# Transformer decoder layer with attention over a context and mixture-of-experts feed-forward

A Trainium2 kernel in raw Bass, and a series of changes to it. Each change is traced through the code, then its result is given.

The kernel runs one instruction stream per engine, ordered by counting semaphores. The context attention is a software pipeline over batches: in each phase of 24 steps, stage A normalises and projects one batch's context, B prepares values and the score shift, C does scores and weighted values, and D finishes the output, with two slots `[s]` for most buffers. Fills of the single work bank `wk` alternate between pe and its readers through `w_filled` and `w_read`. sp loads context tiles and rearranges keys, queries and the maximum row by DMA, and pool normalises and places queries. After the phases, pairs of experts are loaded, their weights split into two fp16 parts, and their outputs summed in PSUM banks 4 to 7.

## The inputs

The reference program's inputs, by name, type and shape:

~~~text
x: float32 [16, 100, 128]
ctx_1024: float32 [16, 1444, 128]
L0_attn_Wh: float32 [128, 128]
L0_attn_bh: float32 [128]
L0_attn_Wq: float32 [128, 128]
L0_attn_bq: float32 [128]
L0_attn_Wk: float32 [128, 128]
L0_attn_bk: float32 [128]
L0_attn_Wv: float32 [128, 128]
L0_attn_bv: float32 [128]
L0_attn_beta: float32 [128]
L0_attn_ln_w: float32 [128]
L0_attn_ln_b: float32 [128]
L0_attn_Wo: float32 [128, 128]
L0_attn_bo: float32 [128]
L0_xattn_qln_g: float32 [128]
L0_xattn_qln_b: float32 [128]
L0_xattn_kvln_g: float32 [128]
L0_xattn_kvln_b: float32 [128]
L0_xattn_Wq: float32 [128, 128]
L0_xattn_Wk: float32 [128, 128]
L0_xattn_Wv: float32 [128, 128]
L0_xattn_Wg: float32 [128, 128]
L0_xattn_bg: float32 [128]
L0_xattn_Wo: float32 [128, 128]
L0_ffn_Wr: float32 [128, 8]
L0_ffn_Wg: float32 [8, 128, 512]
L0_ffn_Wu: float32 [8, 128, 512]
L0_ffn_Wd: float32 [8, 512, 128]
~~~

## The kernel

This version passes the check below. Parts that the changes do not touch are left out, as marked.

~~~python
from contextlib import ExitStack
import concourse.bass as bass
from concourse import mybir
ALU = mybir.AluOpType
ACT = mybir.ActivationFunctionType
AXL = mybir.AxisListType
F32 = mybir.dt.float32
F16 = mybir.dt.float16
P = 128
BANK = 512
EPS = 1e-5
STEPS = 24
MX_PER_STEP = 2
MX_EARLY = 6
FILLS = {1: "Y0", 2: "V0", 3: "V1", 4: "G0", 5: "V2", 6: "O0", 12: "T0", 13: "T1", 14: "T2",
         15: "K0", 16: "K1", 17: "K2", 18: "K3", 20: "M0"}
STAGE_OF = {"T": "A", "K": "A", "V": "B", "M": "B", "Y": "D", "G": "D", "O": "D"}
AHEAD = {"A": 2, "B": 1, "C": 0, "D": -1}
def stages(p, batches):
    return "".join(x for x in "ABCD" if 0 <= p + AHEAD[x] < batches)
def fills_of(has):
    return [FILLS[u] for u in sorted(FILLS) if STAGE_OF[FILLS[u][0]] in has]
def fills_before(p, batches):
    return sum(len(fills_of(stages(q, batches))) for q in range(-2, p))
def mx_units(u, has, units):
    late = MX_EARLY + MX_PER_STEP * u
    early = MX_EARLY - MX_PER_STEP * (STEPS - u)
    found = [(1, late + i) for i in range(MX_PER_STEP) if "B" in has and late + i < units]
    found += [(2, early + i) for i in range(MX_PER_STEP) if "A" in has and early + i >= 0]
    return found
def wait_past(eng, semaphore, value):
    if not isinstance(value, int) or value > 0:
        eng.wait_ge(semaphore, value)
class Ring:
    def __init__(self, psum, filled, read, order):
        self.psum, self.filled_sem, self.read, self.n = psum, filled, read, len(read)
        self.at = {key: i for i, key in enumerate(order)}
    def bank(self, *key):
        return self.psum[:, self.at[key] % self.n, :]
    def start(self, pe, *key):
        i = self.at[key]
        if i >= self.n:
            pe.wait_ge(self.read[i % self.n], i // self.n)
        return self.bank(*key)
    def filled(self, eng, *key):
        eng.wait_ge(self.filled_sem, self.at[key] + 1)
        return self.bank(*key)
    def reader(self, *key):
        return self.read[self.at[key] % self.n]
    def taken(self, eng, *key):
        i = self.at[key]
        eng.wait_ge(self.read[i % self.n], i // self.n + 1)
def decoder_layer(nc, t, out, comb_dram):
    B, N, D = t["x"].shape
    S = t["ctx_1024"].shape[1]
    H, DH = 16, 8
    E = t["L0_ffn_Wr"].shape[1]
    HID = t["L0_ffn_Wg"].shape[2]
    TOK = B * N
    KT = -(-S // P)
    LAST = S - (KT - 1) * P
    GR = 4
    HG = H // GR
    GW = HG * N
    QW = H * N
    RT = -(-QW // P)
    LASTR = QW - (RT - 1) * P
    CH = 3
    CHW = [S // CH + (1 if c < S % CH else 0) for c in range(CH)]
    CHO = [sum(CHW[:c]) for c in range(CH)]
    UNITS = RT * CH
    KC = 4
    KCW = S // KC
    TB = 4
    TW = TOK // TB
    BPB = B // TB
    HC = HID // P
    UPE = TB * HC
    VW = DH + 1
    SCALE = float(DH) ** -0.5
    DEPTH_SCALE = 12 ** -0.5
    NF = len(fills_of("ABCD"))
    assert D == P and STEPS == 2 * KT and KC * KCW == S and B % 2 == 0 and GW <= BANK
    def later(batch, k):
        return batch[0] + (batch[1] + k) // 2, (batch[1] + k) % 2
    def num(batch):
        return 2 * batch[0] + batch[1]
    def unit_slot(s, unit):
        return (UNITS * s + unit) % 2
    def w_at(name, n):
        stage = STAGE_OF[name[0]]
        p = n - AHEAD[stage]
        if isinstance(n, int):
            return fills_before(p, B) + fills_of(stages(p, B)).index(name)
        return NF * p + (fills_before(1, B) - NF + fills_of("ABCD").index(name))
    def phases(eng, phase):
        for p in (-2, -1, 0, 1):
            phase((p // 2, p % 2), stages(p, B))
        with eng.Fori(1, (B - 2) // 2) as j:
            for s in range(2):
                phase((j, s), "ABCD")
        for p in (B - 2, B - 1, B):
            phase((p // 2, p % 2), stages(p, B))
    def widen(ap, n, width):
        return ap.unsqueeze(2).to_broadcast([n, ap.shape[1], width])
    def repeat(ap, n, k):
        return ap.unsqueeze(1).to_broadcast([n, k, ap.shape[1]])
    with ExitStack() as ctx:
        def sb(name, shape, dt=F32, stack=ctx):
            return stack.enter_context(nc.sbuf_tensor(name, shape, dt))
        def sem(name):
            return ctx.enter_context(nc.semaphore(name))
        PS = ctx.enter_context(nc.psum_tensor("PS", [P, 8, BANK], F32))
# ... lines 114 to 142 left out
        GATE = sb("GATE", [N, B, P])
# ... lines 144 to 168 left out
        XT = sb("XT", [P, TOK], stack=early)
        QT = sb("QT", [P, TOK], stack=early)
        KVH = sb("KVH", [N, B, 3 * P], stack=early)
        R = sb("R", [P, 6, P + H], stack=early)
        DEN = sb("DEN", [N, B, H], stack=early)
# ... lines 174 to 178 left out
        LG = sb("LG", [N, B, E], stack=late)
        RK = [sb(f"RK{i}", [N, B, E, E], stack=late) for i in range(2)]
# ... lines 181 to 195 left out
        OT = sb("OT", [P, TOK], stack=late)
# ... lines 197 to 242 left out
        loads += [(Wr[:, :], t["L0_ffn_Wr"])]
        WEIGHTS = 16 * len(loads)
        @block.sync
        def _(sp):
            sp.dma_start(X2[:, :, :], t["x"].rearrange("b n d -> n b d")).then_inc(x_in, 16)
            for dst, src in loads:
                sp.dma_start(dst, src).then_inc(weights_in, 16)
            def load_context(batch):
                n, s = num(batch), batch[1]
                wait_past(sp, ctx_normed, n - 1)
                src = t["ctx_1024"]
                src = src[n] if isinstance(n, int) else src[bass.ds(n, 1)].rearrange("o s d -> (o s) d")
                sp.dma_start(ct[s][:, 0:KT - 1, :],
                             src[0:(KT - 1) * P, :].rearrange("(p t) d -> p t d", p=P)).then_inc(ctx_in[s], 16)
                sp.dma_start(ct[s][0:LAST, KT - 1, :], src[(KT - 1) * P:S, :]).then_inc(ctx_in[s], 16)
            sp.wait_ge(zeros_done, 1)
            load_context((0, 0))
            load_context((0, 1))
            for k in range(TB):
                pre.taken(sp, "Q", k)
            for k, part in enumerate((qhi, qlo, qhi)):
                for g in range(GR):
                    sp.dma_start(qrows[32 * k:32 * k + 32, g, :], part[32 * g:32 * g + 32, :]).then_inc(qrows_in, 16)
            def phase(batch, has):
                if "B" in has:
                    n, s = num(later(batch, 1)), later(batch, 1)[1]
                    sp.wait_ge(qs_done, n + 1)
                    for k, part in enumerate((khi, khi, klo)):
                        for g in range(GR):
                            sp.dma_start(ks[s][32 * k:32 * k + 32, g, :], part[s][32 * g:32 * g + 32, :])\
                              .then_inc(ks_in[s], 16)
                if "A" in has and not (isinstance(batch[0], int) and batch[0] < 0):
                    load_context(later(batch, 2))
                if "B" in has:
                    sp.wait_ge(w_read, w_at("M0", n) + 1)
                    for r in range(RT):
                        sp.dma_start(qs[s][96:97, P * r:P * r + P], mrow[r:r + 1, :]).then_inc(mrow_in[s], 16)
            phases(sp, phase)
            def load_expert(pair, s):
                e = 2 * pair + s
                if not isinstance(pair, int) or pair > 0:
                    sp.wait_ge(d_done, UPE * (e - 1))
                for i, w in enumerate(("Wg", "Wu")):
                    src = t["L0_ffn_" + w]
                    src = src[e] if isinstance(e, int) else src[bass.ds(e, 1)].rearrange("o c h -> (o c) h")
                    sp.dma_start(wst[s][:, i, :], src).then_inc(wst_in[s], 16)
                src = t["L0_ffn_Wd"]
                src = src[e] if isinstance(e, int) else src[bass.ds(e, 1)].rearrange("o h c -> (o h) c")
                sp.dma_start(wd[s][:, :, :], src.rearrange("(k p) c -> p k c", p=P)).then_inc(wd_in[s], 16)
            def load_comb(pair, s):
                e = 2 * pair + s
                if not isinstance(pair, int) or pair > 0:
                    sp.wait_ge(xe_done, e - 1)
                src = comb_dram[e:e + 1, :] if isinstance(e, int) else comb_dram[bass.ds(e, 1), :]
                sp.dma_start(cb[s][:, :], src.to_broadcast([P, TOK])).then_inc(cb_in[s], 16)
            sp.wait_ge(x2_done, 1)
            for s in range(2):
                load_expert(0, s)
            for k in range(TB):
                post.taken(sp, "cT", k)
            sp.dma_start(comb_dram, combT[:, :]).then_inc(comb_stored, 16)
            sp.wait_ge(comb_stored, 16)
            for s in range(2):
                load_comb(0, s)
            with sp.Fori(1, E // 2) as j:
                for s in range(2):
                    load_comb(j, s)
                    load_expert(j, s)
            sp.wait_ge(y_done, 1)
            sp.dma_start(out.rearrange("b n d -> n b d"), X2[:, :, :]).then_inc(stored, 16)
            sp.wait_ge(stored, 16)
        def moments(pool, stat, small, n, k):
            r = [small[0:n, i, 0:k] for i in range(8)]
# ... lines 316 to 330 left out
        def _(pool):
# ... lines 332 to 343 left out
            pool.drain()
            nc.gpsimd.affine_select(out=headmask[:, :], in_=headmask[:, :], compare_op=ALU.is_ge, fill=0.0,
                                    base=DH - 1, pattern=[[DH, H]], channel_multiplier=-1)
            for k in range(1 - P // H, P // H):
                nc.gpsimd.affine_select(out=kvmask[:, 0:P], in_=kvmask[:, 0:P], compare_op=ALU.not_equal, fill=1.0,
                                        base=-H * k, pattern=[[-1, P]], channel_multiplier=1)
                pool.drain()
            nc.gpsimd.tensor_copy(kvmask[:, P:P + H], kvmask[:, 0:H])
            for k in range(3):
                pool.drain()
                nc.gpsimd.tensor_copy(stackmask[32 * k:32 * k + 32, :], headmask[0:32, 0:HG])
            pool.drain()
            nc.gpsimd.memset(ones[:, :], 1.0).then_inc(consts_done, 1)
            def token_moments(count):
                pool.wait_ge(tok_stats, count)
                moments(pool, tstat, tsm, N, B).then_inc(tok_scale, 1)
            def norm_context(batch):
                n, s = num(batch), batch[1]
                pool.wait_ge(ctx_stats, n + 1)
                moments(pool, cstat[s], csm, P, KT)
                pool.drain()
                nc.gpsimd.tensor_tensor(ct[s][:, :, :], ct[s][:, :, :], widen(csm[:, 0, :], P, P), ALU.subtract)
                pool.drain()
                if not isinstance(n, int) or n > 0:
                    pool.wait_ge(w_filled, w_at("T2", n - 1) + 1)
                nc.gpsimd.tensor_tensor(xn[:, :, :], ct[s][:, :, :], widen(csm[:, 1, :], P, P), ALU.mult)\
                  .then_inc(ctx_normed, 1)
            def place_queries(batch):
                n, s = num(batch), batch[1]
                wait_past(pool, mx_filled, UNITS * (n - 1))
                src = qhi[:, n * N:n * N + N] if isinstance(n, int) else qhi[:, bass.ds(n * N, N)]
                nc.gpsimd.tensor_tensor(qbd[s][:, :, :], repeat(src, P, H), widen(headmask[:, :], P, N), ALU.mult)\
                  .then_inc(qbd_done, 1)
            for count in (1, 2):
                token_moments(count)
            for k in range(TB):
                pre.taken(pool, "Q", k)
            def phase(batch, has):
                if "B" in has:
                    n, s = num(later(batch, 1)), later(batch, 1)[1]
                    if isinstance(n, int) and n == 0:
                        pool.wait_ge(qrows_in, 16 * 3 * GR)
                    wait_past(pool, scored, STEPS * (n - 1))
                    pool.wait_ge(w_read, w_at("K3", n) + 1)
                    for g in range(GR):
                        src = qrows[:, g, n * N:n * N + N] if isinstance(n, int) else qrows[:, g, bass.ds(n * N, N)]
                        last = nc.gpsimd.tensor_tensor(
                            qs[s][0:96, g * GW:g * GW + GW].rearrange("p (h q) -> p h q", h=HG),
                            repeat(src, 96, HG), widen(stackmask[:, :], 96, N), ALU.mult)
                    last.then_inc(qs_done, 1)
                if "D" in has:
                    n = num(later(batch, -1))
                    pool.wait_ge(w_read, w_at("Y0", n) + 1)
                    nc.gpsimd.tensor_tensor(y[:, :], y[:, :], vrow[:, :], ALU.add)
                    pool.drain()
                    if isinstance(n, int) and n == 0:
                        pool.wait_ge(gate_done, 1)
                    gate = GATE[:, n, :] if isinstance(n, int) else GATE[:, bass.ds(n, 1), :].rearrange("p o d -> p (o d)")
                    nc.gpsimd.tensor_tensor(y[:, :], y[:, :], gate, ALU.mult).then_inc(y_gated, 1)
                if "A" in has:
                    norm_context(later(batch, 2))
                    place_queries(later(batch, 2))
            phases(pool, phase)
            token_moments(3)
            def split(pair, s):
                pool.wait_ge(wst_in[s], 32 * (pair + 1))
                if not isinstance(pair, int) or pair > 0:
                    pool.wait_ge(d_done, UPE * (2 * pair + s - 1))
                pool.wait_ge(whi_done, 2 * pair + s + 1)
                nc.gpsimd.tensor_tensor(wlo[s][:, :, :], wst[s][:, :, :], whi[s][:, :, :], ALU.subtract)\
                  .then_inc(w_split, 1)
            for s in range(2):
                split(0, s)
            with pool.Fori(1, E // 2) as j:
                for s in range(2):
                    split(j, s)
            token_moments(4)
        @block.scalar
        def _(act):
            act.wait_ge(weights_in, WEIGHTS)
            for k in range(TB):
                src = pre.filled(act, "xT", k)
                nc.scalar.activation(XT[:, TW * k:TW * k + TW], src[:, 0:TW], ACT.Copy).then_inc(pre.reader("xT", k), 1)
            for k in range(TB):
                src = pre.filled(act, "qT", k)
# ... lines 429 to 449 left out
            for k in range(TB):
                src = pre.filled(act, "Q", k)
                nc.scalar.activation(qhi[:, TW * k:TW * k + TW], src[:, 0:TW], ACT.Copy).then_inc(qhi_done, 1)
            for k in range(TB):
                pre.taken(act, "gate", k)
            nc.scalar.activation(GATE[:, :, :], GATE[:, :, :], ACT.Sigmoid).then_inc(gate_done, 1)
            pre.taken(act, "bias")
            def read_work(name, batch):
                n, s = num(batch), batch[1]
                kind, k = name[0], int(name[1])
                act.wait_ge(w_filled, w_at(name, n) + 1)
                if kind == "T":
                    w = min(4 * P, S - 4 * P * k)
                    nc.scalar.activation(xnT[s][:, 4 * P * k:4 * P * k + w], wk[:, 0:w], ACT.Copy).then_inc(w_read, 1)
                if kind == "K":
                    if k == 0:
                        wait_past(act, mx_filled, UNITS * (n - 1))
                        if not isinstance(batch[0], int) or batch[0] > 0:
                            act.wait_ge(ks_in[s], 16 * 3 * GR * batch[0])
                    nc.scalar.activation(khi[s][:, KCW * k:KCW * k + KCW], wk[:, 0:KCW], ACT.Identity,
                                         bias=kbias[:, 0:1]).then_inc(khi_done, 1)
                if kind == "V":
                    if k == 0:
                        wait_past(act, pv_done, STEPS * (n - 1))
                    full = min(4, KT - 1 - 4 * k)
                    dst = vs[s][:, 4 * k * H:(4 * k + full) * H, 0:DH]
                    ins = nc.scalar.activation(dst, wk[:, 0:full * P].rearrange("p (h d) -> p h d", d=DH), ACT.Copy)
                    if full < 4:
                        ins = nc.scalar.activation(vs[s][0:LAST, (KT - 1) * H:KT * H, 0:DH],
                                                   wk[0:LAST, full * P:full * P + P].rearrange("p (h d) -> p h d", d=DH),
                                                   ACT.Copy)
                    ins.then_inc(w_read, 1)
                if kind == "G":
                    nc.scalar.activation(yT[:, :], wk[:, 0:N], ACT.Copy).then_inc(w_read, 1)
            def phase(batch, has):
                for u in range(STEPS):
                    if "C" in has:
                        n, h, w = num(batch), u % 2, P if u // 2 < KT - 1 else LAST
                        act.wait_ge(scored, STEPS * n + u + 1)
                        wait_past(act, pv_done, STEPS * n + u - 1)
                        nc.scalar.activation(pr[h][0:w, :, :, :].rearrange("p g h q -> p g (h q)"), score[h][0:w],
                                             ACT.Exp, scale=SCALE).then_inc(exp_done, 1)
                    name = FILLS.get(u)
                    if name and name[0] in "TKVG" and STAGE_OF[name[0]] in has:
                        read_work(name, later(batch, AHEAD[STAGE_OF[name[0]]]))
# ... lines 495 to 497 left out
            for k in range(TB):
                src = post.filled(act, "x2T", k)
                nc.scalar.activation(X2T[:, TW * k:TW * k + TW], src[:, 0:TW], ACT.Copy)
                nc.scalar.activation(x2hi[:, TW * k:TW * k + TW], src[:, 0:TW], ACT.Copy).then_inc(x2hi_done, 1)
            act.wait_ge(logits_less_max, 1)
            nc.scalar.activation(ex[:, :, :], ex[:, :, :], ACT.Exp).then_inc(exped, 1)
            for k in range(TB):
                src = post.filled(act, "cT", k)
                nc.scalar.activation(combT[:, TW * k:TW * k + TW], src[0:E, 0:TW], ACT.Copy)\
                  .then_inc(post.reader("cT", k), 1)
            def expert(pair, s):
                e = 2 * pair + s
                if not isinstance(pair, int) or pair > 0:
                    act.wait_ge(d_done, UPE * (e - 1))
                act.wait_ge(wst_in[s], 32 * (pair + 1))
                nc.scalar.activation(whi[s][:, :, :], wst[s][:, :, :], ACT.Copy).then_inc(whi_done, 1)
                act.wait_ge(xe_done, e + 1)
                nc.scalar.activation(xehi[s][:, :], xe[:, :], ACT.Copy).then_inc(xehi_done, 1)
                for i in range(UPE):
                    act.wait_ge(gu_filled, UPE * e + i + 1)
                    if not isinstance(pair, int) or pair > 0 or UPE * s + i >= 2:
                        act.wait_ge(h_done, UPE * e + i - 1)
                    nc.scalar.activation(sg[i % 2][:, :], PS[:, 2 * (i % 2), 0:TW], ACT.Silu).then_inc(silu_done, 1)
# ... lines 521 to 529 left out
        def _(dve):
# ... lines 531 to 540 left out
            def token_norm(src, dst, count):
                for b in range(B):
                    last = nc.vector.bn_stats(tstat[:, b, :], src[:, b, :])
                last.then_inc(tok_stats, 1)
                dve.wait_ge(tok_scale, count)
                nc.vector.tensor_tensor(dst[:, :, :], src[:, :, :], widen(tsm[:, 0, :], N, P), ALU.subtract)
                dve.drain()
                return nc.vector.tensor_tensor(dst[:, :, :], dst[:, :, :], widen(tsm[:, 1, :], N, P), ALU.mult)
# ... lines 549 to 589 left out
            dve.drain()
            nc.vector.tensor_tensor(GATE[:, :, :], GATE[:, :, :], KVH[:, :, 2 * P:3 * P], ALU.mult).then_inc(attn_done, 1)
            for k in range(TB):
                src = pre.filled(dve, "o", k)
                blk = slice(BPB * k, BPB * k + BPB)
                nc.vector.tensor_tensor(GATE[:, blk, :], src[0:N, :].rearrange("p (b c) -> p b c", b=BPB),
                                        repeat(arow["bo"][:, :], N, BPB), ALU.add).then_inc(pre.reader("o", k), 1)
                dve.drain()
                if k == 0:
# ... lines 599 to 613 left out
            for k in range(TB):
                src = pre.filled(dve, "gate", k)
                nc.vector.tensor_tensor(GATE[:, BPB * k:BPB * k + BPB, :], src[0:N, :].rearrange("p (b c) -> p b c", b=BPB),
                                        repeat(xrow["bg"][:, :], N, BPB), ALU.add).then_inc(pre.reader("gate", k), 1)
            def context_stats(batch, tiles):
                n, s = num(batch), batch[1]
                for k in tiles:
                    if k == 0:
                        dve.wait_ge(ctx_in[s], 32 * (batch[0] + 1))
                    w = P if k < KT - 1 else LAST
                    ins = nc.vector.bn_stats(cstat[s][0:w, k, :], ct[s][0:w, k, :])
                    if k == KT - 1:
                        ins.then_inc(ctx_stats, 1)
            def read_work(name, batch):
                n, s = num(batch), batch[1]
                kind, k = name[0], int(name[1])
                dve.wait_ge(w_filled, w_at(name, n) + 1)
                if kind == "K":
                    dve.wait_ge(khi_done, KC * n + k + 1)
                    cols = slice(KCW * k, KCW * k + KCW)
                    nc.vector.scalar_tensor_tensor(klo[s][:, cols], wk[:, 0:KCW], kbias[:, 0:1], khi[s][:, cols],
                                                   ALU.add, ALU.subtract).then_inc(w_read, 1)
                if kind == "M":
                    nc.vector.tensor_scalar(mrow[:, :], wk[0:RT, 0:P], -1.0, None, ALU.mult).then_inc(w_read, 1)
                if kind == "Y":
                    blocks = wk[0:N, :].rearrange("p (h g c i) -> p g h c i", h=2, g=2, c=HG)
                    for g in range(2):
                        nc.vector.reciprocal(rden[:, g::2, :], blocks[:, g, :, :, VW * g + DH])
                    dve.drain()
                    yv = y[:, :].rearrange("p (h g c d) -> p g h c d", h=2, g=2, c=HG)
                    for h in range(2):
                        for g in range(2):
                            ins = nc.vector.tensor_tensor(
                                yv[:, g, h], blocks[:, g, h, :, VW * g:VW * g + DH],
                                widen(rden[:, 2 * h + g, :], N, DH), ALU.mult)
                    ins.then_inc(w_read, 1)
                if kind == "O":
                    at = (slice(n, n + 1) if isinstance(n, int) else bass.ds(n, 1))
                    nc.vector.tensor_tensor(X2[:, at, :].rearrange("p o d -> p (o d)"), wk[0:N, 0:P],
                                            X1[:, at, :].rearrange("p o d -> p (o d)"), ALU.add).then_inc(w_read, 1)
            def phase(batch, has):
                for u in range(STEPS):
                    if u == 0 and "D" in has:
                        n = num(later(batch, -1))
                        dve.wait_ge(pv_done, STEPS * (n + 1))
                        if not isinstance(n, int) or n > 0:
                            dve.wait_ge(w_filled, w_at("Y0", n - 1) + 1)
                        nc.vector.tensor_copy(pvs[:, :], pvp).then_inc(pv_copied, 1)
                    name = FILLS.get(u)
                    if name and name[0] in "YO" and STAGE_OF[name[0]] in has:
                        read_work(name, later(batch, AHEAD[STAGE_OF[name[0]]]))
                    for ahead, unit in mx_units(u, has, UNITS):
                        n = num(later(batch, ahead))
                        rt, c = unit // CH, unit % CH
                        w = P if rt < RT - 1 else LASTR
                        dve.wait_ge(mx_filled, UNITS * n + unit + 1)
                        nc.vector.reduce_max(mxs[0:w, rt, c:c + 1], mxp[unit_slot(later(batch, ahead)[1], unit)][0:w, 0:CHW[c]], AXL.X)\
                          .then_inc(mx_reduced, 1)
                        if unit == UNITS - 1:
                            dve.drain()
                            nc.vector.reduce_max(mx[:, :], mxs[:, :, :], AXL.X).then_inc(max_done, 1)
                    if "A" in has and 1 <= u < 1 + KT // 2:
                        context_stats(later(batch, 2), (2 * u - 2, 2 * u - 1))
                    if name and name[0] in "KM" and STAGE_OF[name[0]] in has:
                        read_work(name, later(batch, AHEAD[STAGE_OF[name[0]]]))
            phases(dve, phase)
            dve.drain()
            token_norm(X2, X2, 3).then_inc(x2_done, 1)
            for k in range(TB):
                src = post.filled(dve, "x2T", k)
                dve.wait_ge(x2hi_done, k + 1)
                cols = slice(TW * k, TW * k + TW)
                nc.vector.tensor_tensor(x2lo[:, cols], src[:, 0:TW], x2hi[:, cols], ALU.subtract)\
                  .then_inc(post.reader("x2T", k), 1)
            nc.vector.memset(zero[:, :], 0.0)
# ... lines 689 to 715 left out
            dve.drain()
            nc.vector.tensor_tensor(ex[:, :, :], ex[:, :, :], widen(rsm[:, 1, :], N, E), ALU.mult).then_inc(comb_done, 1)
            def scale_tokens(pair, s):
                e = 2 * pair + s
                dve.wait_ge(cb_in[s], 16 * (pair + 1))
                if not isinstance(pair, int) or pair > 0:
                    dve.wait_ge(d_done, UPE * (e - 1))
                nc.vector.tensor_tensor(xe[:, :], X2T[:, :], cb[s][:, :], ALU.mult).then_inc(xe_done, 1)
                dve.wait_ge(xehi_done, e + 1)
                nc.vector.tensor_tensor(xelo[s][:, :], xe[:, :], xehi[s][:, :], ALU.subtract).then_inc(xelo_done, 1)
            def expert(pair, s):
                e = 2 * pair + s
                scale_tokens(pair, s)
                for i in range(UPE):
                    dve.wait_ge(silu_done, UPE * e + i + 1)
                    if not isinstance(pair, int) or pair > 0 or UPE * s + i >= 2:
                        dve.wait_ge(d_done, UPE * e + i - 1)
                    nc.vector.tensor_tensor(hh[i % 2][:, :], sg[i % 2][:, :], PS[:, 2 * (i % 2) + 1, 0:TW], ALU.mult)\
                      .then_inc(h_done, 1)
# ... lines 735 to 748 left out
        def _(pe):
            def transpose_tokens(ring, name, src):
                for k in range(TB):
                    dst = ring.start(pe, name, k)
                    for i in range(BPB):
                        last = nc.tensor.transpose(dst[:, N * i:N * i + N], src[:, BPB * k + i, :], ident[0:N, 0:N])
                    last.then_inc(ring.filled_sem, 1)
            def project(ring, name, rhs):
                for k in range(TB):
                    dst = ring.start(pe, name, k)
                    for i in range(BPB):
                        b = BPB * k + i
                        last = nc.tensor.matmul(dst[0:N, P * i:P * i + P], XT[:, N * b:N * b + N], rhs, start=True, stop=True)
                    last.then_inc(ring.filled_sem, 1)
# ... lines 763 to 780 left out
            for b in range(B):
                nc.tensor.matmul(pre.start(pe, "kvh", b)[0:N, 0:3 * P], XT[:, N * b:N * b + N], aWkvh[:, :],
                                 start=True, stop=True).then_inc(pre.filled_sem, 1)
            for k in range(TB):
                pre.taken(pe, "qT", k)
# ... lines 786 to 806 left out
            for k in range(TB):
                pre.taken(pe, "qnT", k)
                nc.tensor.matmul(pre.start(pe, "Q", k)[:, 0:TW], xWT[:, 0, :], XT[:, TW * k:TW * k + TW],
                                 start=True, stop=True).then_inc(pre.filled_sem, 1)
            project(pre, "gate", xWT[:, 3, :])
            for k in range(TB):
# ... lines 813 to 816 left out
            def fill_work(name, batch):
                n, s = num(batch), batch[1]
                kind, k = name[0], int(name[1])
                wait_past(pe, w_read, w_at(name, n))
                if kind == "T":
                    if k == 0:
                        pe.wait_ge(ctx_normed, n + 1)
                    for i in range(4 * k, min(4 * k + 4, KT)):
                        w = P if i < KT - 1 else LAST
# ... lines 826 to 843 left out
                if kind == "O":
                    pe.wait_ge(w_read, w_at("G0", n) + 1)
                    last = nc.tensor.matmul(wk[0:N, 0:P], yT[:, :], xWT[:, 4, :], start=True, stop=True)
                last.then_inc(w_filled, 1)
            def max_unit(batch, unit):
                n, s = num(batch), batch[1]
                rt, c = unit // CH, unit % CH
                w = P if rt < RT - 1 else LASTR
                if unit == 0:
                    pe.wait_ge(qbd_done, n + 1)
                    pe.wait_ge(khi_done, KC * (n + 1))
                wait_past(pe, mx_reduced, UNITS * n + unit - 1)
                rows = qbd[s][:, :, :].rearrange("p h q -> p (h q)")[:, P * rt:P * rt + w]
                nc.tensor.matmul(mxp[unit_slot(s, unit)][0:w, 0:CHW[c]], rows, khi[s][:, CHO[c]:CHO[c] + CHW[c]],
                                 start=True, stop=True).then_inc(mx_filled, 1)
            def score_step(batch, u):
                n, s = num(batch), batch[1]
                kt, h = u // 2, u % 2
                w = P if kt < KT - 1 else LAST
                if u == 0:
                    pe.wait_ge(ks_in[s], 16 * 3 * GR * (batch[0] + 1))
                    pe.wait_ge(qs_done, n + 1)
                    pe.wait_ge(mrow_in[s], 16 * RT * (batch[0] + 1))
                wait_past(pe, exp_done, STEPS * n + u - 1)
                for g in range(2):
                    group = 2 * h + g
                    last = nc.tensor.matmul(score[h][0:w, g, :], ks[s][:, group, P * kt:P * kt + w],
                                            qs[s][:, GW * group:GW * group + GW], start=True, stop=True)
                last.then_inc(scored, 1)
            def value_step(batch, u):
                n, s = num(batch), batch[1]
                kt, h = u // 2, u % 2
                if u == 0:
                    wait_past(pe, pv_copied, n)
                    pe.wait_ge(w_read, w_at("V2", n) + 1)
                pe.wait_ge(exp_done, STEPS * n + u + 1)
                for c in range(HG):
                    place = kt * H + 2 * (HG * h + c)
# ... lines 882 to 885 left out
                last.then_inc(pv_done, 1)
            def phase(batch, has):
                for u in range(STEPS):
                    if "C" in has:
                        score_step(batch, u)
                    name = FILLS.get(u)
                    if name and STAGE_OF[name[0]] in has:
                        fill_work(name, later(batch, AHEAD[STAGE_OF[name[0]]]))
                    for ahead, unit in mx_units(u, has, UNITS):
                        max_unit(later(batch, ahead), unit)
                    if "C" in has and u > 0:
                        value_step(batch, u - 1)
                if "C" in has:
                    value_step(batch, STEPS - 1)
# ... lines 900 to 908 left out
            pe.wait_ge(comb_done, 1)
            for k in range(TB):
                dst = post.start(pe, "cT", k)
                for i in range(BPB):
                    last = nc.tensor.transpose(dst[0:E, N * i:N * i + N], ex[:, BPB * k + i, :], ident[0:N, 0:N])
                last.then_inc(post.filled_sem, 1)
            for k in range(TB):
                post.taken(pe, "cT", k)
            for k in range(TB):
                nc.tensor.matmul(PS[:, 4 + k, 0:TW], zero[:, :], x2hi[:, TW * k:TW * k + TW], start=True, stop=True)
            def expert(pair, s):
                e = 2 * pair + s
                pe.wait_ge(w_split, e + 1)
                pe.wait_ge(xelo_done, e + 1)
                pe.wait_ge(wd_in[s], 16 * (pair + 1))
                def up(i):
                    tb, c = i // HC, i % HC
                    cols, hid = slice(TW * tb, TW * tb + TW), slice(P * c, P * c + P)
                    if not isinstance(pair, int) or pair > 0 or UPE * s + i >= 2:
                        pe.wait_ge(h_done, UPE * e + i - 1)
                    for m, (hi, lo) in enumerate(((x2hi, x2lo), (xehi[s], xelo[s]))):
                        dst = PS[:, 2 * (i % 2) + m, 0:TW]
                        nc.tensor.matmul(dst, whi[s][:, m, hid], hi[:, cols], start=True, stop=False)
                        nc.tensor.matmul(dst, whi[s][:, m, hid], lo[:, cols], start=False, stop=False)
                        last = nc.tensor.matmul(dst, wlo[s][:, m, hid], hi[:, cols], start=False, stop=True)
                    last.then_inc(gu_filled, 1)
                def down(i):
                    tb, c = i // HC, i % HC
                    pe.wait_ge(h_done, UPE * e + i + 1)
                    nc.tensor.matmul(PS[:, 4 + tb, 0:TW], wd[s][:, c, :], hh[i % 2][:, :], start=False, stop=True,
                                     skip_group_check=True).then_inc(d_done, 1)
                for i in range(UPE):
                    up(i)
                    if i:
                        down(i - 1)
                down(UPE - 1)
            expert(0, 0)
            expert(0, 1)
            with pe.Fori(1, E // 2) as j:
# ... lines 948 to 955 left out
def kernel(**inputs):
# ... lines 957 to 962 left out
    for name, value in inputs.items():
        a = _np.ascontiguousarray(value)
        arrays[f"in_{name}"] = a
        tensors[name] = nc.dram_tensor(f"in_{name}", a.shape, _mybir.dt.from_np(a.dtype), kind="ExternalInput").ap()
    shape = tensors["x"].shape
    out = nc.dram_tensor("out", shape, F32, kind="ExternalOutput").ap()
    comb = nc.dram_tensor("comb", (tensors["L0_ffn_Wr"].shape[1], shape[0] * shape[1]), F32, kind="Internal").ap()
# ... lines 970 to 973 left out
~~~

## The check

Each version is built for the chip and then run in the instruction-level simulator with its race detector on. The run must end, and the outputs must be finite and agree with the reference within bounds. A version can fail by a data race (a PSUM bank conflict among them), a semaphore race, a deadlock, NaN or inf, wrong values, a read of memory that it has not written, or a refusal by the build. The simulator fills memory that was never written with NaN and refuses most reads of bytes that still belong to an earlier tile.

## Change 1, to the kernel above

~~~diff
--- before.py
+++ after.py
@@ -31,6 +31,8 @@
 def wait_past(eng, semaphore, value):
     if not isinstance(value, int) or value > 0:
         eng.wait_ge(semaphore, value)
+def settle(eng, value):
+    return value if isinstance(value, int) else eng.snap(value)
 class Ring:
     def __init__(self, psum, filled, read, order):
         self.psum, self.filled_sem, self.read, self.n = psum, filled, read, len(read)
@@ -266,7 +268,9 @@
             def phase(batch, has):
                 if "B" in has:
                     n, s = num(later(batch, 1)), later(batch, 1)[1]
-                    sp.wait_ge(qs_done, n + 1)
+                    read, used = settle(sp, w_at("K3", n) + 1), settle(sp, STEPS * (n - 1))
+                    sp.wait_ge(w_read, read)
+                    wait_past(sp, scored, used)
                     for k, part in enumerate((khi, khi, klo)):
                         for g in range(GR):
                             sp.dma_start(ks[s][32 * k:32 * k + 32, g, :], part[s][32 * g:32 * g + 32, :])\
@@ -281,7 +285,9 @@
             def load_expert(pair, s):
                 e = 2 * pair + s
                 if not isinstance(pair, int) or pair > 0:
-                    sp.wait_ge(d_done, UPE * (e - 1))
+                    split, used = settle(sp, e - 1), settle(sp, UPE * (e - 1))
+                    sp.wait_ge(w_split, split)
+                    sp.wait_ge(d_done, used)
                 for i, w in enumerate(("Wg", "Wu")):
                     src = t["L0_ffn_" + w]
                     src = src[e] if isinstance(e, int) else src[bass.ds(e, 1)].rearrange("o c h -> (o c) h")
@@ -350,7 +356,6 @@
                 pool.drain()
             nc.gpsimd.tensor_copy(kvmask[:, P:P + H], kvmask[:, 0:H])
             for k in range(3):
-                pool.drain()
                 nc.gpsimd.tensor_copy(stackmask[32 * k:32 * k + 32, :], headmask[0:32, 0:HG])
             pool.drain()
             nc.gpsimd.memset(ones[:, :], 1.0).then_inc(consts_done, 1)
@@ -384,7 +389,6 @@
                     if isinstance(n, int) and n == 0:
                         pool.wait_ge(qrows_in, 16 * 3 * GR)
                     wait_past(pool, scored, STEPS * (n - 1))
-                    pool.wait_ge(w_read, w_at("K3", n) + 1)
                     for g in range(GR):
                         src = qrows[:, g, n * N:n * N + N] if isinstance(n, int) else qrows[:, g, bass.ds(n * N, N)]
                         last = nc.gpsimd.tensor_tensor(
@@ -915,7 +919,7 @@
             for k in range(TB):
                 post.taken(pe, "cT", k)
             for k in range(TB):
-                nc.tensor.matmul(PS[:, 4 + k, 0:TW], zero[:, :], x2hi[:, TW * k:TW * k + TW], start=True, stop=True)
+                nc.tensor.matmul(PS[:, 4 + k, 0:TW], zero[:, :], x2hi[:, TW * k:TW * k + TW], start=True, stop=False)
             def expert(pair, s):
                 e = 2 * pair + s
                 pe.wait_ge(w_split, e + 1)
@@ -935,7 +939,7 @@
                 def down(i):
                     tb, c = i // HC, i % HC
                     pe.wait_ge(h_done, UPE * e + i + 1)
-                    nc.tensor.matmul(PS[:, 4 + tb, 0:TW], wd[s][:, c, :], hh[i % 2][:, :], start=False, stop=True,
+                    nc.tensor.matmul(PS[:, 4 + tb, 0:TW], wd[s][:, c, :], hh[i % 2][:, :], start=False, stop=False,
                                      skip_group_check=True).then_inc(d_done, 1)
                 for i in range(UPE):
                     up(i)
~~~

The change makes sp wait on w_read, scored and w_split directly, drops a drain and a w_read wait in pool, and sets stop=False on the zeroing and down matmuls. Two things are to be checked: whether sp's new waits cover every access to ks, khi, klo and wst that its loads must follow, and whether PS[:, 4 + tb] accumulates and reads back correctly without a stop=True matmul.

Before its key copies sp awaits `w_read` at `w_at("K3", n) + 1`, which dve raises after reading `khi[s]` and writing `klo[s]`, and `scored` at `STEPS * (n - 1)`, which ends batch n - 2's reads of `ks[s]`. `w_split` at e - 1 follows both readers of `wst[s]`, since `split` awaits `whi_done`. These loads are covered.

From the zeroing matmuls on, banks 4 to 7 see no `stop=True`, so the group that each opens is still open when the sum is read. The flag has no effect on the chip, and the written-bits that the `start=True` matmul sets still make every `down` add; a check that objected to an open group would do so after the phases.

Pool's constants come far earlier. The copy into `kvmask[:, P:P + H]` spans 128 partitions, so Q7 core 2 writes partitions 32-47. At k = 1 the `stackmask` copy reads `headmask[0:32, 0:HG]` and writes partitions 32-63, so core 0, which serves an instruction's first 16 partitions, writes 32-47. The Trainium skill's page "GPSIMD Engine Reference" says consecutive Pool instructions are no barrier between cores. Without `pool.drain()` the two cores write the same 16 partitions unordered, a race although the buffers differ.

Verdict: it fails with a data race.

Result: the version failed with a data race.

~~~text
RaceCondition: Serialization hazard (Pool instruction with Q7 core 2 writing SBUF partitions 32-47 then Pool instruction with Q7 core 0 writing SBUF partitions 32-47): the earlier instruction is Pool instruction #30 and engine Pool is only synchronized with Pool instructions through #29 when the current instruction issues; two Q7 cores both reading, or both writing, the same 16 SBUF partitions at the same time can corrupt data and hang the Pool engine (seen on trn2 hardware). Make the Pool engine wait for the earlier instruction's completion before it issues the current one.
Earlier instruction:
I-473 :  PL TensorCopy out=[dt.float32@kvmask_set+128:[[144, 128], [1, 16]]] in=[dt.float32@kvmask_set:[[144, 128], [1, 16]]] 
Current instruction:
[cut]
~~~

## Change 2, to the kernel above

~~~diff
--- before.py
+++ after.py
@@ -935,7 +935,7 @@
                 def down(i):
                     tb, c = i // HC, i % HC
                     pe.wait_ge(h_done, UPE * e + i + 1)
-                    nc.tensor.matmul(PS[:, 4 + tb, 0:TW], wd[s][:, c, :], hh[i % 2][:, :], start=False, stop=True,
+                    nc.tensor.matmul(PS[:, 4 + tb, 0:TW], wd[s][:, c, :], hh[i % 2][:, :], start=False, stop=False,
                                      skip_group_check=True).then_inc(d_done, 1)
                 for i in range(UPE):
                     up(i)
~~~

The change sets stop=False instead of stop=True on the matmul in down that accumulates into PS[:, 4 + tb]. Two things are to be checked: whether the final read of PS[:, 4 + tb] is valid when its last matmul carries stop=False, and whether every down matmul still adds to the sum begun by the zeroing matmul.

Each zeroing matmul into `PS[:, 4 + k, 0:TW]` carries `start=True, stop=True`, so it opens a group on one of banks 4 to 7 and closes it in the same instruction. A `down` matmul carries `start=False`, which opens no group, and `skip_group_check=True`, which exempts it from the group check. No group is left open on these banks when the sum is read. The Trainium skill's page "PSUM — Partial Sum Buffer" states that the last-matmul flag has no observable effect on the chip. `d_done` still rises once per `down`, UPE times per expert.

Accumulation depends on the written-bits. The zeroing matmul sets them on all 128 partitions and columns 0:TW of its bank and leaves zeros there, for k = 0 to TB - 1 = 3. `down` addresses the same partitions and columns in bank 4 + tb, with `tb` = `i // HC` from 0 to 3, so every write finds its bits set and adds. After the zeroing, the printed `start=True` matmuls are those in `up`, which clear bits within their own banks, `2 * (i % 2) + m`, banks 0 to 3. All HC contributions per expert reach each sum.

Verdict: it passes the check.

Result: the version passed the check.

## Change 3, to the kernel above

~~~diff
--- before.py
+++ after.py
@@ -10,10 +10,12 @@
 BANK = 512
 EPS = 1e-5
 STEPS = 24
-MX_PER_STEP = 2
-MX_EARLY = 6
-FILLS = {1: "Y0", 2: "V0", 3: "V1", 4: "G0", 5: "V2", 6: "O0", 12: "T0", 13: "T1", 14: "T2",
-         15: "K0", 16: "K1", 17: "K2", 18: "K3", 20: "M0"}
+MX_EARLY = 10
+MX_FROM = 18
+STATS_FROM = 6
+MX_UNTIL = 17
+FILLS = {1: "Y0", 3: "V0", 4: "V1", 5: "V2", 9: "T0", 10: "T1", 11: "T2",
+         13: "K0", 14: "K1", 15: "K2", 16: "K3", 18: "M0", 20: "G0", 22: "O0"}
 STAGE_OF = {"T": "A", "K": "A", "V": "B", "M": "B", "Y": "D", "G": "D", "O": "D"}
 AHEAD = {"A": 2, "B": 1, "C": 0, "D": -1}
 def stages(p, batches):
@@ -23,11 +25,12 @@
 def fills_before(p, batches):
     return sum(len(fills_of(stages(q, batches))) for q in range(-2, p))
 def mx_units(u, has, units):
-    late = MX_EARLY + MX_PER_STEP * u
-    early = MX_EARLY - MX_PER_STEP * (STEPS - u)
-    found = [(1, late + i) for i in range(MX_PER_STEP) if "B" in has and late + i < units]
-    found += [(2, early + i) for i in range(MX_PER_STEP) if "A" in has and early + i >= 0]
-    return found
+    def late(v):
+        return MX_EARLY + min(v, MX_UNTIL) * (units - MX_EARLY) // MX_UNTIL
+    def first(v):
+        return max(0, v - MX_FROM) * MX_EARLY // (STEPS - MX_FROM)
+    found = [(1, k) for k in range(late(u), late(u + 1)) if "B" in has]
+    return found + [(2, k) for k in range(first(u), first(u + 1)) if "A" in has]
 def wait_past(eng, semaphore, value):
     if not isinstance(value, int) or value > 0:
         eng.wait_ge(semaphore, value)
@@ -93,13 +96,13 @@
         if isinstance(n, int):
             return fills_before(p, B) + fills_of(stages(p, B)).index(name)
         return NF * p + (fills_before(1, B) - NF + fills_of("ABCD").index(name))
-    def phases(eng, phase):
+    def phases(eng, phase, peeled=2):
         for p in (-2, -1, 0, 1):
             phase((p // 2, p % 2), stages(p, B))
-        with eng.Fori(1, (B - 2) // 2) as j:
+        with eng.Fori(1, (B - peeled) // 2) as j:
             for s in range(2):
                 phase((j, s), "ABCD")
-        for p in (B - 2, B - 1, B):
+        for p in range(B - peeled, B + 1):
             phase((p // 2, p % 2), stages(p, B))
     def widen(ap, n, width):
         return ap.unsqueeze(2).to_broadcast([n, ap.shape[1], width])
@@ -249,7 +252,10 @@
                 sp.dma_start(dst, src).then_inc(weights_in, 16)
             def load_context(batch):
                 n, s = num(batch), batch[1]
-                wait_past(sp, ctx_normed, n - 1)
+                if isinstance(n, int) and n < 4:
+                    wait_past(sp, ctx_normed, n - 1)
+                else:
+                    sp.wait_ge(scored, STEPS * (n - 3))
                 src = t["ctx_1024"]
                 src = src[n] if isinstance(n, int) else src[bass.ds(n, 1)].rearrange("o s d -> (o s) d")
                 sp.dma_start(ct[s][:, 0:KT - 1, :],
@@ -264,20 +270,23 @@
                 for g in range(GR):
                     sp.dma_start(qrows[32 * k:32 * k + 32, g, :], part[32 * g:32 * g + 32, :]).then_inc(qrows_in, 16)
             def phase(batch, has):
+                ahead = later(batch, 3)
+                if not isinstance(batch[0], int) or 2 <= num(ahead) < B:
+                    load_context(ahead)
                 if "B" in has:
                     n, s = num(later(batch, 1)), later(batch, 1)[1]
-                    sp.wait_ge(qs_done, n + 1)
+                    if isinstance(n, int):
+                        sp.wait_ge(w_read, w_at("K3", n) + 1)
+                        wait_past(sp, scored, STEPS * (n - 1))
                     for k, part in enumerate((khi, khi, klo)):
                         for g in range(GR):
                             sp.dma_start(ks[s][32 * k:32 * k + 32, g, :], part[s][32 * g:32 * g + 32, :])\
                               .then_inc(ks_in[s], 16)
-                if "A" in has and not (isinstance(batch[0], int) and batch[0] < 0):
-                    load_context(later(batch, 2))
                 if "B" in has:
                     sp.wait_ge(w_read, w_at("M0", n) + 1)
                     for r in range(RT):
                         sp.dma_start(qs[s][96:97, P * r:P * r + P], mrow[r:r + 1, :]).then_inc(mrow_in[s], 16)
-            phases(sp, phase)
+            phases(sp, phase, peeled=4)
             def load_expert(pair, s):
                 e = 2 * pair + s
                 if not isinstance(pair, int) or pair > 0:
@@ -379,18 +388,8 @@
             for k in range(TB):
                 pre.taken(pool, "Q", k)
             def phase(batch, has):
-                if "B" in has:
-                    n, s = num(later(batch, 1)), later(batch, 1)[1]
-                    if isinstance(n, int) and n == 0:
-                        pool.wait_ge(qrows_in, 16 * 3 * GR)
-                    wait_past(pool, scored, STEPS * (n - 1))
-                    pool.wait_ge(w_read, w_at("K3", n) + 1)
-                    for g in range(GR):
-                        src = qrows[:, g, n * N:n * N + N] if isinstance(n, int) else qrows[:, g, bass.ds(n * N, N)]
-                        last = nc.gpsimd.tensor_tensor(
-                            qs[s][0:96, g * GW:g * GW + GW].rearrange("p (h q) -> p h q", h=HG),
-                            repeat(src, 96, HG), widen(stackmask[:, :], 96, N), ALU.mult)
-                    last.then_inc(qs_done, 1)
+                if "A" in has:
+                    norm_context(later(batch, 2))
                 if "D" in has:
                     n = num(later(batch, -1))
                     pool.wait_ge(w_read, w_at("Y0", n) + 1)
~~~

The change respaces FILLS and mx_units, moves context loads a batch earlier, and in pool's phase puts a norm_context call where the qs placement stood. Two things are to be checked: whether qs[s] is filled and qs_done reaches n + 1 before score_step needs them, and whether norm_context runs once per batch so that ctx_normed, ct and xn stay in step.

The block taken from the head of pool's `phase` held the only `last.then_inc(qs_done, 1)` and the only writes to `qs[s][0:96, ...]` there. `score_step` awaits `qs_done` at n + 1, which is 1 for batch 0, so pe would park there. That is stage "C", first entered in phase 0, and phase -2 already holds another fault.

In phase -2 `stages` gives "A", and pool calls `norm_context(later(batch, 2))` at the head and again in the unchanged block before `place_queries`: two calls for batch 0. The first ends with `ctx_normed` at 1. sp, in phase -1, loads batch 2 into `ct[0]` as soon as `wait_past(sp, ctx_normed, n - 1)` sees that 1.

In the printed lines the second call awaits only `ctx_stats` at 1. dve raised that after `ctx_in[0]` reached 32, the two DMAs of batch 0, and it says nothing of the next two, which carry the count on to 64. The call's subtract can read and write `ct[0]` while those DMAs write it, a data race. It also subtracts the mean a second time and raises `ctx_normed` a second time for the batch.

Verdict: it fails with a data race.

Result: the version failed with a data race.

~~~text
RaceCondition: Single-core race (core 0)
READ(ct0) without proper synchronization with prior op WRITE(ct0) that updates ctx_in0 to 48, but this READ only waited on ctx_in0 >= 32. The prior op is SDMA packets on HWDGE queue of SP (qSPDynamicHW) engines 0,1,2,3,4,5,6,7,8,9,10,11,12,13,14,15 (#41 on engine 0).
Prior Instruction I-99 :  SP DMACopy wait:S[ctx_normed]>=1 out=[dt.float32@ct0_set:[[1536, 128], [1, 1408]]] in=[dt.float32@in_ctx_1024_set+369664:[[1408, 128], [1, 1408]]] queue=qSPDynamicHW mode=Copy oob_is_err=True cce_op=AluOpType.bypass single_packet=False ant_dge_precooked=True  update:S[ctx_in0]+=16
Current Instruction I-599 :  PL TensorTensor out=[dt.float32@ct0_set:[[1536, 128], [1, 1536]]] in=[dt.float32@ct0_set:[[1536, 128], [1, 1536]], dt.float32@csm_set:[[96, 128], [1, 12], [0, 128]]] op=AluOpType.subtract 
~~~

## Change 4, to the kernel above

~~~diff
--- before.py
+++ after.py
@@ -384,7 +384,6 @@
                     if isinstance(n, int) and n == 0:
                         pool.wait_ge(qrows_in, 16 * 3 * GR)
                     wait_past(pool, scored, STEPS * (n - 1))
-                    pool.wait_ge(w_read, w_at("K3", n) + 1)
                     for g in range(GR):
                         src = qrows[:, g, n * N:n * N + N] if isinstance(n, int) else qrows[:, g, bass.ds(n * N, N)]
                         last = nc.gpsimd.tensor_tensor(
@@ -409,7 +408,8 @@
                 pool.wait_ge(wst_in[s], 32 * (pair + 1))
                 if not isinstance(pair, int) or pair > 0:
                     pool.wait_ge(d_done, UPE * (2 * pair + s - 1))
-                pool.wait_ge(whi_done, 2 * pair + s + 1)
+                nc.gpsimd.tensor_copy(whi[s][:, :, :], wst[s][:, :, :])
+                pool.drain()
                 nc.gpsimd.tensor_tensor(wlo[s][:, :, :], wst[s][:, :, :], whi[s][:, :, :], ALU.subtract)\
                   .then_inc(w_split, 1)
             for s in range(2):
~~~

The change removes pool's w_read wait before the qs placement and has split compute whi[s] with a tensor_copy and a drain instead of waiting on whi_done. Two things are to be checked: whether sp's copies of khi and klo into ks[s], gated by qs_done, follow the K3 read, and whether the writes of whi[s] by act and pool are ordered.

In its "B" block, sp's only wait before copying `khi[s]` and `klo[s]` into `ks[s]` is `sp.wait_ge(qs_done, n + 1)`. pool raises `qs_done` after four `tensor_tensor` instructions that read `qrows` and write `qs[s]`. The removed wait asked for `w_read` at `w_at("K3", n) + 1`, which is 7 for batch 0: three "T" and four "K" reads. It alone tied `qs_done` to act's four writes of `khi[0]`.

In phase -1, with n = 0, pool awaits `qrows_in` at 16 * 3 * GR = 192; `wait_past` on `scored` is skipped. The placements then run and `qs_done` becomes 1. Meanwhile seven fills of the one `wk` bank must go by, each after the first held by `wait_past(pe, w_read, w_at(name, n))`, and `khi[0]` receives its first column only with "K0", the fourth. Nothing else holds sp, whose first copies take `khi[0]`, so they read bytes that were never written.

`whi[s]` is a second fault: act and pool both write it after `wst_in[s]`, and no wait orders one against the other. `split` stands after `phases(pool, phase)`, so the key copies of phase -1 are met first.

Verdict: it reads memory that it has not written, or goes out of bounds.

Result: the version read memory that it had not written, or went out of bounds.

~~~text
RuntimeError: Attempt to read data for sbuf tensor khi0 (id: 50) accessed memory that's uninitialized
~~~

## Change 5, to the kernel above

~~~diff
--- before.py
+++ after.py
@@ -863,7 +863,7 @@
                 if u == 0:
                     pe.wait_ge(ks_in[s], 16 * 3 * GR * (batch[0] + 1))
                     pe.wait_ge(qs_done, n + 1)
-                    pe.wait_ge(mrow_in[s], 16 * RT * (batch[0] + 1))
+                    pe.wait_ge(mrow_in[s], 16 * (batch[0] + 1))
                 wait_past(pe, exp_done, STEPS * n + u - 1)
                 for g in range(2):
                     group = 2 * h + g
~~~

The change lowers the mrow_in[s] value that score_step awaits at its first step from 16 * RT * (batch[0] + 1) to 16 * (batch[0] + 1). Two things are to be checked: whether that value implies that all RT copies into qs[s][96:97] have landed before the score matmuls read the row, and whether in later rounds it can be met only by the current batch's copies.

For each batch sp issues RT copies into `qs[s][96:97, P * r:P * r + P]`, and each adds 16 to `mrow_in[s]`, 16 * RT in all. RT is at least 2, since the early units 0 to 5 take `rt` = `unit // CH` with CH = 3 and so reach row tile 1. The wait stands at u == 0 only, yet u = 0 reads groups 0 and 1 of the row and u = 1 reads groups 2 and 3.

For batch 0 pe awaits 16. sp issues all RT copies with no wait between them, and the Trainium skill's page "DMA: Bandwidth & Descriptors" says that DMAs in flight on one semaphore mix their engines' increments. A count of 16 can come from one copy or from parts of several, so no copy is proven landed. `ks_in[s]` and `qs_done` count other writes. This is a semaphore race at the first wait, with score matmuls free to read the row early.

In the next round `batch[0]` is 1 and pe awaits 32, which round 0's copies supply on their own, so the wait can pass with none of the current batch's copies done.

Verdict: it fails with a semaphore race.

Result: the version failed with a semaphore race.

~~~text
SemaphoreRace: PE (I-4118) waits for semaphore $119 mrow_in0 >= 16, which can be met by SP (I-112) (incremented it to 16) and also by SP (I-116) (incremented it to 80): on hardware the wait may pass after either.
~~~
